# A change to a kernel

A Trainium2 kernel in Tile for eight cores. Each change is traced through the code before it is run; then its result is given, and at the end why.

## The inputs

The reference program's inputs, by name, type and shape, before any split over the cores:

~~~text
x: bfloat16 [8, 2048, 64]
adj: bfloat16 [2048, 2048]
L0_gnn_H: bfloat16 [2048, 64]
L0_gnn_W: bfloat16 [64, 64]
L0_gnn_W_ind: bfloat16 [64, 64]
L0_gnn_a_node: bfloat16 [64]
L0_gnn_a_gn: bfloat16 [64]
L0_gnn_a_ge: bfloat16 [64]
L0_gnn_fcW: bfloat16 [64, 128]
L0_gnn_fcb: bfloat16 [128]
L0_gnn_av: bfloat16 [128]
L1_gnn_W: bfloat16 [64, 64]
L2_gnn_node_embeddings: bfloat16 [2048, 16]
L2_gnn_weights_pool: bfloat16 [16, 4, 64, 64]
L2_gnn_bias_pool: bfloat16 [16, 64]
L3_gnn_intervention_value: bfloat16 [1, 64]
L3_gnn_W1: bfloat16 [64, 128]
L3_gnn_b1: bfloat16 [64]
L3_gnn_W2: bfloat16 [64, 64]
L3_gnn_b2: bfloat16 [64]
~~~

## The kernel

This version passes the check below. Parts that the changes do not touch are left out, as marked.

~~~python
import concourse.bass as bass
from concourse import mybir
BF = mybir.dt.bfloat16
F32 = mybir.dt.float32
I32 = mybir.dt.int32
ALU = mybir.AluOpType
ACTF = mybir.ActivationFunctionType
AX = mybir.AxisListType.X
G8 = [list(range(8))]
NEG = 1.0e9
EPS = 1e-5
NT = 8
CAP = 512
def input_shard_spec():
    return {}
def exchange(tc, dst, src, pattern, mode="repeat"):
    with tc.collective(replica_groups=G8, shared_outs=[dst], sems=1) as cc:
        (recv,) = cc.sems
        inc = cc.remote_dma_broadcast_einops(dst, src, remote_sem=recv, **{mode: pattern})
        cc.wait_inc(recv, inc, acquire=[dst])
def kernel(tc, ins, outs):
    nc = tc.nc
    V, S_, P_, T = nc.vector, nc.scalar, nc.gpsimd, nc.tensor
    pid = nc.sync.partition_id()
    from contextlib import ExitStack
    with ExitStack() as es:
        cst = es.enter_context(tc.sbuf_pool(name="cst", bufs=1))
        pp = es.enter_context(tc.psum_pool(name="pp", bufs=1))
        midctx = tc.sbuf_pool(name="mid", bufs=1, side="right")
        mid = midctx.__enter__()
        lw = es.enter_context(tc.sbuf_pool(name="lw", bufs=1))
        earlyctx = tc.sbuf_pool(name="early", bufs=1)
        ear = earlyctx.__enter__()
        cur = [mid]
        def e_(shape, dt=BF, name="e"):
            return ear.tile(shape, dt, name=name)
        wk = mid
        def c(shape, dt=BF, name="c"):
            return cur[0].tile(shape, dt, name=name)
        def k_(shape, dt=BF, name="k"):
            return cst.tile(shape, dt, name=name)
        def big(shape=[128, 512], dt=F32):
            return pp.tile(shape, dt, tag="big", bufs=4, name="big")
        def acc(shape=[128, 512], dt=F32):
            return pp.tile(shape, dt, tag="acc", bufs=2, name="acc")
        def sm(shape, dt=F32):
            return pp.tile(shape, dt, tag="sm", bufs=2, name="sm")
# ... lines 48 to 50 left out
        idf = k_([128, 128], F32, name="idf")
        V.memset(idf[:], 1.0)
        P_.affine_select(out=idf[:], in_=idf[:], compare_op=ALU.is_equal, fill=0.0, base=0,
                         pattern=[[-1, 128]], channel_multiplier=1)
        idb = k_([128, 128], name="idb")
        V.tensor_copy(out=idb[:], in_=idf[:])
        onesb = k_([128, 128], name="onesb")
        V.memset(onesb[:], 1.0)
        ub = c([128, 128], name="ub")
# ... lines 60 to 66 stand in the diff
        onesf = c([64, 128], F32, name="onesf")
        V.memset(onesf[:], 1.0)
        x = ins["x"]
        H = ins["L0_gnn_H"]
        emb = ins["L2_gnn_node_embeddings"]
        ld = nc.sync.dma_start
        hn = e_([128, 16, 64], name="hn")
        ld(out=hn[:], in_=H[:, :].rearrange("(p k) e -> p k e", k=16))
        w0 = c([64, 64], name="w0")
        S_.dma_start(out=w0[:], in_=ins["L0_gnn_W"][:, :])
        a3 = c([64, 3], name="a3")
        for i, k in enumerate(("L0_gnn_a_node", "L0_gnn_a_gn", "L0_gnn_a_ge")):
            S_.dma_start(out=a3[:, i:i + 1], in_=ins[k][:].rearrange("(p o) -> p o", o=1))
        xbe = e_([128, 16, 64], name="xbe")
        ld(out=xbe[:].rearrange("p k f -> p (k f)").unsqueeze(1),
# ... lines 82 to 84 left out
        fcb = c([128, 1], name="fcb")
        ld(out=fcb[:], in_=ins["L0_gnn_fcb"][:].rearrange("(p o) -> p o", o=1))
        av = c([128, 1], name="av")
        ld(out=av[:], in_=ins["L0_gnn_av"][:].rearrange("(p o) -> p o", o=1))
        adjl = ear.tile([128, 2, 2048], BF, tag="adjl", name="adjl")
        ld(out=adjl[:].rearrange("p t m -> p (t m)").unsqueeze(1),
           in_=ins["adj"][:, :].rearrange("(p r t) m -> p r (t m)", r=8, t=2)[:, bass.ds(pid, 1), :])
        hl = c([128, 2, 64], name="hl")
        ld(out=hl[:].rearrange("p t e -> p (t e)").unsqueeze(1),
           in_=H[:, :].rearrange("(p r t) e -> p r (t e)", r=8, t=2)[:, bass.ds(pid, 1), :])
        xl = c([128, 2, 8, 64], name="xl")
# ... lines 96 to 98 left out
        embn = k_([128, 16, 16], name="embn")
        ld(out=embn[:], in_=emb[:, :].rearrange("(p k) d -> p k d", k=16))
        embl = c([128, 2, 16], name="embl")
# ... lines 102 to 122 left out
        bpool = k_([16, 64], name="bpool")
# ... lines 124 to 128 left out
        def evac(i, out, in_):
            if i % 2:
                S_.copy(out=out, in_=in_)
            else:
                V.tensor_copy(out=out, in_=in_)
        def bdiag(src, name):
            o = c([128, 128], name=name)
            V.memset(o[:], 0.0)
            V.tensor_copy(out=o[0:64, 0:64], in_=src)
            V.tensor_copy(out=o[64:128, 64:128], in_=src)
            return o
        wext = c([65, 66], name="wext")
# ... lines 141 to 145 left out
        wad = c([128, 6], name="wad")
        V.memset(wad[:], 0.0)
        capt = e_([128, 16, 64], F32, name="capt")
        V.tensor_scalar(out=capt[:], in0=hn[:], scalar1=0.0, scalar2=3.0e38, op0=ALU.is_gt, op1=ALU.mult)
        ps = sm([64, 64], BF)
        T.transpose(out=ps[:], in_=w0[:], identity=idb[0:64, 0:64])
        wt2 = c([64, 2, 64], name="wt2")
        V.tensor_copy(out=wt2[:], in_=ps[:].unsqueeze(1).to_broadcast([64, 2, 64]))
        ps = sm([128, 3])
        T.matmul(ps[:], lhsT=wt2[:].rearrange("p a f -> p (a f)"), rhs=a3[:], start=True, stop=True)
        wa = c([128, 3], F32, name="wa")
        V.tensor_copy(out=wa[:], in_=ps[:])
        V.tensor_copy(out=wad[0:64, 0:1], in_=wa[0:64, 0:1])
        V.tensor_copy(out=wad[64:128, 1:2], in_=wa[64:128, 0:1])
        V.tensor_tensor(out=wad[0:64, 2:3], in0=wa[0:64, 0:1], in1=wad[0:64, 0:1], op=ALU.subtract)
        V.tensor_tensor(out=wad[64:128, 3:4], in0=wa[64:128, 0:1], in1=wad[64:128, 1:2], op=ALU.subtract)
        V.tensor_copy(out=wad[0:64, 4:5], in_=wa[0:64, 1:2])
        V.tensor_copy(out=wad[64:128, 5:6], in_=wa[64:128, 1:2])
        xT2 = e_([128, 8, 128], name="xT2")
        ps = big([128, 8, 128], BF)
        for j in range(8):
            T.transpose(out=ps[:, j, :], in_=xbe[:, 2 * j:2 * j + 2, :].rearrange("p k f -> p (k f)"), identity=idb[:])
        V.tensor_copy(out=xT2[:, 0:4], in_=ps[:, 0:4])
        S_.copy(out=xT2[:, 4:8], in_=ps[:, 4:8])
        ps = sm([128, 16])
        for j in range(8):
            for g in range(2):
                T.matmul(ps[:, 2 * j:2 * j + 2], lhsT=xT2[:, j, :], rhs=wad[:, 2 * g:2 * g + 2], start=(g == 0), stop=(g == 1))
        sraw = c([128, 16], F32, name="sraw")
# ... lines 175 to 180 stand in the diff
        mx = c([128, 64], F32, name="mx")
        V.tensor_reduce(out=mx[:], in_=L[:].rearrange("p k e -> p e k"), axis=AX, op=ALU.max)
        adjTl = lw.tile([128, 16, 256], BF, tag="adjTl", name="adjTl")
        adjT = k_([128, 8, 16, 256], name="adjT")
        def adj_tr(h):
            ps = big([128, 2, 256], BF)
            for k2 in range(2):
                k = h * 2 + k2
                for t in range(2):
                    T.transpose(out=ps[:, k2, t * 128:t * 128 + 128], in_=adjl[:, t, k::16], identity=idb[:])
            S_.copy(out=adjTl[:, h * 2:h * 2 + 2, :], in_=ps[:])
        ps = sm([64, 128])
        T.transpose(out=ps[:], in_=mx[:], identity=idf[:])
        m64 = c([64, 1], F32, name="m64")
        V.tensor_reduce(out=m64[:], in_=ps[:], axis=AX, op=ALU.max)
        md = c([64, 64], F32, name="md")
# ... lines 197 to 219 stand in the diff
        V.tensor_reduce(out=cnt[:], in_=h01l[:], axis=AX, op=ALU.add)
        zz = c([128, 2], F32, name="zz")
        V.tensor_scalar(out=zz[:], in0=cnt[:], scalar1=0.0, scalar2=None, op0=ALU.is_equal)
        nz = c([128, 2], BF, name="nz")
        V.tensor_scalar(out=nz[:], in0=cnt[:], scalar1=0.0, scalar2=None, op0=ALU.is_gt)
        heff = e_([128, 2, 64], F32, name="heff")
        V.tensor_tensor(out=heff[:], in0=h01l[:], in1=zz[:].unsqueeze(2).to_broadcast([128, 2, 64]), op=ALU.max)
        V.scalar_tensor_tensor(out=cnt[:], in0=zz[:], scalar=64.0, in1=cnt[:], op0=ALU.mult, op1=ALU.add)
        cntb = c([128, 2], name="cntb")
# ... lines 229 to 244 stand in the diff
        V.tensor_scalar(out=aggf[:], in0=ps[:, 0:64], scalar1=rden[:], scalar2=None, op0=ALU.mult)
        ex = c([64, 64], F32, name="ex")
        S_.activation(out=ex[:], in_=aggf[:], func=ACTF.Exp)
        V.tensor_scalar(out=payf[0:64, 32:33], in0=ps[:, 65:66], scalar1=rden[:], scalar2=None, op0=ALU.mult)
        V.tensor_copy(out=pay[0:64, 0:64], in_=aggf[:])
# ... lines 250 to 257 stand in the diff
                for k in range(16):
                    for h in range(2):
                        T.matmul(ps[h * 64:h * 64 + 64, :], lhsT=xs[:, 2 * j + h, k, :], rhs=adjTl[:, k, :],
                                 start=(k == 0), stop=(k == 15))
                    if k % 4 == 3:
                        if k == 15:
                            S_.copy(out=xiT[:, j, :], in_=ps[:])
                        yield
        indg = ind_chunks()
        def fill(n=1):
            for _ in range(n):
                next(indg, None)
        for h in range(4, 8):
# ... lines 271 to 276 stand in the diff
        T.matmul(ps[:], lhsT=fcw2[0:64, :], rhs=heT[:], start=True, stop=True)
        incl = e_([128, 2, 64], F32, name="incl")
        for t in range(2):
            V.tensor_tensor_scan(out=incl[:, t, :], data0=onesb[:, 0:64], data1=heff[:, t, :], initial=base[:, t:t + 1],
                                 op0=ALU.mult, op1=ALU.add)
        iq = e_([128, 2, 64], I32, name="iq")
        V.tensor_scalar(out=iq[:], in0=incl[:], scalar1=-1.0, scalar2=None, op0=ALU.add)
# ... lines 284 to 294 stand in the diff
                T.matmul(ps[:, t:t + 1], lhsT=adjTl[:, k, t * 128:t * 128 + 128], rhs=onesb[:, 0:1],
                         start=(k == 0), stop=(k == 15))
        V.tensor_copy(out=payf[:, 34:36], in_=ps[:])
# ... lines 298 to 303 stand in the diff
                dst = adjT[:, :, q * 4:q * 4 + 4, :].rearrange("p r k c -> p r (k c)")
                inc = cc.remote_dma_broadcast_einops(
                    dst, adjTl[:, q * 4:q * 4 + 4, :].rearrange("p k c -> p (k c)"), remote_sem=cc.sems[q],
                    repeat="R p f -> S p R f")
                cc.wait_inc(cc.sems[q], inc, acquire=[dst])
            inc = cc.remote_dma_broadcast_einops(aggf32[:], payf[:], remote_sem=cc.sems[4], repeat="R p f -> S p R f")
            cc.wait_inc(cc.sems[4], inc, acquire=[aggf32[:]])
# ... lines 311 to 350 stand in the diff
        ps = big([128, NT, 128], BF)
        for j in range(NT):
            T.transpose(out=ps[:, j, :], in_=OE[:, j, :], identity=idb[:])
        V.tensor_copy(out=OET[:], in_=ps[:])
        S_.mul(out=OEN[:], in_=ps[:], mul=-1.0)
        nzp = c([128, NT], F32, name="nzp")
        ps = sm([128, NT])
        for j in range(NT):
# ... lines 359 to 364 stand in the diff
        lgl = c([128, 2, 8], name="lgl")
        V.tensor_tensor(out=lgl[:], in0=aggf32[:, :, 32:34].rearrange("p b i -> p i b"), in1=lgh[:], op=ALU.subtract)
        agb, seh, agl, sel = lgh[:, 0, :], lgh[:, 1, :], lgl[:, 0, :], lgl[:, 1, :]
        ps = sm([128, NT, 8])
        for j in range(NT):
            T.matmul(ps[:, j, :], lhsT=SS[:, j, :], rhs=hgl[:, j // 4, :], start=True, stop=False)
            T.matmul(ps[:, j, :], lhsT=OET[:, j, :], rhs=agb, start=False, stop=False)
            T.matmul(ps[:, j, :], lhsT=OET[:, j, :], rhs=agl, start=False, stop=True)
# ... lines 373 to 403 stand in the diff
        zps, uus = {}, {}
        def pd(j):
            dp = big([128, 8, 64])
            T.matmul(dp[:], lhsT=SS[:, j, :], rhs=hloc[:, j // 4, :], start=True, stop=False)
            T.matmul(dp[:], lhsT=OEN[:, j, :], rhs=agr, start=False, stop=True)
            zps[j] = wk.tile([128, 8, 64], BF, tag="zp", bufs=2, name="zp")
            V.tensor_tensor(out=zps[j][:], in0=dp[:], in1=bc(beta, j), op=ALU.mult)
        def pz(j):
            ap_ = big([128, 8, 64])
            T.matmul(ap_[:], lhsT=OET[:, j, :], rhs=agr, start=True, stop=False)
            T.matmul(ap_[:], lhsT=idb[:], rhs=zps[j][:], start=False, stop=True)
            ee = wk.tile([128, 8, 64], BF, tag="ee", bufs=2, name="ee")
            S_.activation(out=ee[:], in_=ap_[:], func=ACTF.Exp)
            rr = wk.tile([128, 8, 64], BF, tag="rr", bufs=2, name="rr")
            S_.activation(out=rr[:], in_=ap_[:], func=ACTF.Relu)
            zps[j] = ee, rr
        def pq(j):
            ee, rr = zps[j]
            qq = wk.tile([128, 8, 64], BF, tag="qq", bufs=2, name="qq")
            V.scalar_tensor_tensor(out=qq[:], in0=ee[:], scalar=1.0, in1=rr[:], op0=ALU.min, op1=ALU.add)
            uu = wk.tile([128, 8, 64], BF, tag="uu", bufs=3, name="uu")
            V.scalar_tensor_tensor(out=uu[:], in0=qq[:], scalar=-1.0, in1=bc(wgt, j), op0=ALU.add, op1=ALU.mult)
            uus[j] = uu
        def pn(j):
            t = j // 4
            T.matmul(num[t][:], lhsT=ST[:, j, :], rhs=uus[j][:], start=(j % 4 == 0), stop=(j % 4 == 3))
            if j % 4 == 3:
                V.tensor_tensor(out=gg[:, t, :].rearrange("p (b f) -> p b f", b=8), in0=num[t][:],
                                in1=rdn[:, t, :].unsqueeze(2).to_broadcast([128, 8, 64]), op=ALU.mult)
        wibd = bdiag(wi[:], "wibd")
        fcz = c([128, 2, 128], name="fcz")
        V.memset(fcz[:], 0.0)
        V.tensor_copy(out=fcz[0:64, 0], in_=fcw2[0:64, :])
        V.tensor_copy(out=fcz[64:128, 1], in_=fcw2[0:64, :])
        scs = c([128, 2, 2, 8], F32, name="scs")
        mean = c([128, 2], name="mean")
# ... lines 440 to 461 stand in the diff
        xlc = xl
        v4 = lambda a: a[:].rearrange("p t (b f) -> p t b f", b=8)
        bc8 = lambda a: a.unsqueeze(2).to_broadcast([128, 8, 64])
        xm = c([128, 2, 8], F32, name="xm")
        im = c([128, 2, 8], F32, name="im")
        gm = c([128, 2, 8], F32, name="gm")
        def x_mean():
            ps = sm([128, 2, 8])
            for t in range(2):
                for j in range(4):
                    T.matmul(ps[:, t, 2 * j:2 * j + 2], lhsT=xlT[:, j, t * 128:t * 128 + 128], rhs=mean[:], start=True, stop=True)
            V.tensor_copy(out=xm[:], in_=ps[:])
            for t in range(2):
                P_.tensor_tensor(out=xlc[:, t], in0=xl[:, t], in1=bc8(xm[:, t, :]), op=ALU.subtract)
        def industry(t):
            ps = big()
            for j in range(4):
# ... lines 479 to 492 stand in the diff
            P_.tensor_tensor(out=xlc[:, t], in0=xlc[:, t], in1=ggc[:, t], op=ALU.add)
            V.tensor_tensor(out=cc_[:, t, :], in0=scs[:, 0, t, :], in1=psc[:, 0, :], op=ALU.subtract)
            S_.activation(out=cc_[:, t, :], in_=cc_[:, t, :], func=ACTF.Tanh, scale=0.5)
            V.tensor_scalar(out=cc_[:, t, :], in0=cc_[:, t, :], scalar1=0.5, scalar2=0.5, op0=ALU.mult, op1=ALU.add)
# ... lines 497 to 503 stand in the diff
            for i in range(4):
                T.transpose(out=ps[:, i * 128:i * 128 + 128], in_=embn[:, q * 4 + i, :], identity=idb[:])
            evac(q, embT[:, q * 512:q * 512 + 512], ps[:])
        elT = c([16, 256], name="elT")
        ps = sm([16, 256], BF)
        for t in range(2):
            T.transpose(out=ps[:, t * 128:t * 128 + 128], in_=embl[:, t, :], identity=idb[:])
        V.tensor_copy(out=elT[:], in_=ps[:])
        aptTl = lw.tile([128, 16, 256], BF, tag="adjTl", name="aptTl")
        apl = ear.tile([128, 2, 2048], BF, tag="adjl", name="apl")
        ast = {}
        def apt_mm(t):
            m4 = c([128, 4], F32, name="m4_%d" % t)
            gps = [acc(), acc(), big(), big()]
            for q in range(4):
                T.matmul(gps[q][:], lhsT=elT[:, t * 128:t * 128 + 128], rhs=embT[:, q * 512:q * 512 + 512], start=True, stop=True)
                V.tensor_reduce(out=m4[:, q:q + 1], in_=gps[q][:], axis=AX, op=ALU.max)
            nm = c([128, 1], F32, name="nm%d" % t)
            V.tensor_reduce(out=nm[:], in_=m4[:], axis=AX, op=ALU.max)
            V.tensor_scalar(out=nm[:], in0=nm[:], scalar1=0.0, scalar2=-1.0, op0=ALU.max, op1=ALU.mult)
            ast[t] = gps, nm
        def apt_exp(t):
            gps, nm = ast[t]
            enm = c([128, 1], F32, name="enm%d" % t)
            S_.activation(out=enm[:], in_=nm[:], func=ACTF.Exp)
            ep = ear.tile([128, 4, 512], BF, tag="ep", name="ep")
            for q in range(4):
                S_.activation(out=ep[:, q, :], in_=gps[q][:], func=ACTF.Exp, bias=nm[:])
            ast[t] = ep, enm
        def apt_nrm(t):
            ep, enm = ast[t]
            ssum = c([128, 1], F32, name="ssum%d" % t)
            V.tensor_scalar(out=ep[:], in0=ep[:], scalar1=enm[:], scalar2=0.0, op0=ALU.max, op1=ALU.add,
                            accum_out=ssum[:])
            rs = c([128, 1], F32, name="rs%d" % t)
            V.reciprocal(out=rs[:], in_=ssum[:])
            V.tensor_scalar(out=apl[:, t, :], in0=ep[:].rearrange("p q c -> p (q c)"), scalar1=rs[:], scalar2=None, op0=ALU.mult)
        def apt_tr(h):
            ps = big([128, 2, 256], BF)
            for k2 in range(2):
                k = h * 2 + k2
# ... lines 545 to 583 stand in the diff
        V.tensor_scalar(out=onec[:], in0=cc_[:, 1, 0:1], scalar1=0.0, scalar2=1.0, op0=ALU.mult, op1=ALU.add)
        epst = k_([128, 1], F32, name="epst")
        V.tensor_scalar(out=epst[:], in0=onec[:], scalar1=EPS, scalar2=None, op0=ALU.mult)
        x1l = mid.tile([128, 8, 2, 64], BF, tag="hloc", name="x1l")
        for t in range(2):
            norm(nc, wk, epst, dds[t], x1l[:, :, t, :], 8)
        x1 = k_([128, 16, 64], name="x1")
        with tc.collective(replica_groups=G8, shared_outs=[x1[:]], sems=1, stream="x1") as cc:
            dst = x1[:].rearrange("p (r t) f -> p r (t f)", t=2)
            inc = cc.remote_dma_broadcast_einops(dst, x1l[:].rearrange("p b t f -> p b (t f)"), remote_sem=cc.sems[0],
                                                 rearrange="R p S f -> S p R f")
            cc.wait_inc(cc.sems[0], inc, acquire=[dst])
# ... lines 596 to 598 left out
        def tr64(src, name, dup=True):
            ps = sm([64, 64], BF)
            T.transpose(out=ps[:], in_=src, identity=idb[0:64, 0:64])
            o = k_([128 if dup else 64, 64], name=name)
# ... lines 603 to 606 left out
        def center(ap, shape, name, out):
            m = k_(shape[:-1], F32, name=name)
            V.tensor_reduce(out=m[:], in_=ap, axis=AX, op=ALU.add)
            V.tensor_scalar(out=m[:], in0=m[:], scalar1=-1.0 / 64, scalar2=None, op0=ALU.mult)
            P_.tensor_tensor(out=out, in0=ap, in1=m[:].unsqueeze(len(shape) - 1).to_broadcast(shape), op=ALU.add)
# ... lines 612 to 615 left out
        V.tensor_copy(out=degA[:], in_=aggf32[:, :, 34:36])
        dinv = k_([128, 16], F32, name="dinv")
        S_.activation(out=dinv[:], in_=degA[:].rearrange("p r t -> p (r t)"), func=ACTF.Sqrt, bias=onec[:])
        V.reciprocal(out=dinv[:], in_=dinv[:])
        embf = k_([128, 16, 16], F32, name="embf")
        V.tensor_copy(out=embf[:], in_=embn[:])
        def tapp(ps, lhs, ch, k0, k1, last=True):
# ... lines 623 to 640 left out
        y1 = k_([128, 16, 64], name="y1")
        for ch in range(4):
            V.tensor_tensor(out=y1[:, 4 * ch:4 * ch + 4, :], in0=x1[:, 4 * ch:4 * ch + 4, :],
                            in1=dinv[:, 4 * ch:4 * ch + 4].unsqueeze(2).to_broadcast([128, 4, 64]), op=ALU.mult)
        a12 = k_([128, 16, 2, 64], name="a12")
        apx = k_([128, 16, 2, 64], name="apx")
        y1k = lambda k: y1[:, k, :]
        def app1(ch):
            ps = big()
            tapp(ps, y1k, ch, 0, 16, False)
            for i in range(4):
                h = i % 2
                T.matmul(ps[h * 64:h * 64 + 64, i * 128:i * 128 + 128], lhsT=y1k(4 * ch + i), rhs=idb[:],
                         start=False, stop=(i >= 2))
            return tev(ps)
        def post1(ch, uT):
            ps = acc([128, 4, 64])
            for i in range(4):
                pmm(ps, i, uT, i * 128, w1c[:], True, True)
            z = lw.tile([128, 4, 64], F32, tag="z", bufs=2, name="z")
            cs = slice(4 * ch, 4 * ch + 4)
# ... lines 662 to 667 stand in the diff
        u[1] = app1(1)
        post1(0, u[0])
        for h in range(4):
            apt_tr(h)
        u[2] = app1(2)
# ... lines 673 to 678 stand in the diff
        weT = tr64(w31[:, 64:128], "weT")
        w2T = tr64(w32[:], "w2T", False)
        w2c = k_([64, 64], name="w2c")
# ... lines 682 to 689 stand in the diff
        m2T = k_([128, 64], name="m2T")
        V.tensor_copy(out=m2T[0:64, :], in_=ps[:, 0:64])
        V.tensor_copy(out=m2T[64:128, :], in_=ps[:, 0:64])
        m1T = k_([64, 64], name="m1T")
        V.tensor_copy(out=m1T[:], in_=ps[:, 64:128])
        ps = sm([1, 128])
        T.matmul(ps[:, 0:64], lhsT=b2col[:], rhs=weT[0:64, :], start=True, stop=True)
        T.matmul(ps[:, 64:128], lhsT=b2col[:], rhs=wvT[:], start=True, stop=True)
        wrow = k_([1, 128], F32, name="wrow")
        V.tensor_copy(out=wrow[:], in_=ps[:])
        V.tensor_tensor(out=wrow[:, 64:128], in0=wrow[:, 64:128], in1=b1row[:], op=ALU.add)
        rst = k_([128, 3, 64], name="rst")
        V.memset(rst[:], 0.0)
        V.tensor_copy(out=rst[0:64, 0], in_=wvT[:])
        V.tensor_copy(out=rst[96:97, 0], in_=b1row[:])
        V.tensor_copy(out=rst[0:64, 1], in_=m1T[:])
        V.tensor_copy(out=rst[64:65, 1], in_=wrow[:, 0:64])
        V.tensor_copy(out=rst[96:97, 1], in_=wrow[:, 64:128])
        V.tensor_copy(out=rst[0:64, 2], in_=w2c[:])
        V.tensor_copy(out=rst[96:97, 2], in_=b2c[:])
        ps = sm([16, 128])
        T.transpose(out=ps[:], in_=degA[:].rearrange("p r t -> p (r t)"), identity=idf[:])
        degT = k_([16, 128], name="degT")
        V.tensor_copy(out=degT[:], in_=ps[:])
        degd = nc.dram_tensor("degd", [16, 128], BF)
        nc.sync.dma_start(out=degd[:, :], in_=degT[:])
        V.tensor_tensor(out=praw[64:128, 1], in0=praw[64:128, 1], in1=praw[64:128, 0], op=ALU.subtract)
# ... lines 717 to 748 stand in the diff
        def ev(i, out, in_):
            if i % 2:
                S_.copy(out=out, in_=in_)
            else:
                V.tensor_copy(out=out, in_=in_)
        pa1 = [big([128, 4, 64]) for _ in range(4)]
# ... lines 755 to 764 left out
        for ch in range(4):
            P_.tensor_tensor(out=xb2[:, 4 * ch:4 * ch + 4, :], in0=apx[:, 4 * ch:4 * ch + 4, 1, :],
                             in1=eb[:, 4 * ch:4 * ch + 4, :], op=ALU.add)
        pkA = c([128, 2048], name="pkA")
        pkB = c([128, 2048], name="pkB")
        def pack(dst, src, ch):
            ps = sm([128, 512], BF)
            for i in range(4):
                T.transpose(out=ps[:, i * 128:i * 128 + 128], in_=src[:, 4 * ch + i].rearrange("p a f -> p (a f)"), identity=idb[:])
            ev(ch + 1, dst[:, ch * 512:ch * 512 + 512], ps[:])
# ... lines 775 to 832 left out
        V.tensor_copy(out=v0[:], in_=x3[:, 0, :])
        V.tensor_copy(out=v0[0:1, :], in_=iv[:])
        vk = lambda k: v0[:] if k == 0 else x3[:, k, :]
        outS = aptp.tile([128, 8, 16, 64], BF, tag="aptT", name="outS")
# ... lines 837 to 845 left out
        def post3(s, ch, uT, hN):
            src, dst = hTs[s % 2], hTs[(s + 1) % 2]
# ... lines 848 to 865 left out
        def fin(ch):
# ... lines 867 to 872 left out
            dst = outS[:, :, 4 * ch:4 * ch + 4, :].rearrange("p b k f -> p b (k f)")
            inc = co.remote_dma_broadcast_einops(dst, xo[:, 4 * ch:4 * ch + 4, :].rearrange("p k f -> p (k f)"),
                                                 remote_sem=co.sems[ch], repeat="R p f -> S p R f")
            co.wait_inc(co.sems[ch], inc, acquire=[dst])
# ... lines 877 to 881 left out
        before = [lambda: ds(14), lambda: ds(15)]
        cctx = None
        for s in range(3):
            hN = wk.tile([128, 16, 64], BF, tag="hN", bufs=2, name="hN") if s < 2 else None
            if s == 2:
                cctx = tc.collective(replica_groups=G8, shared_outs=[outS[:]], sems=4, stream="out")
# ... lines 888 to 935 left out
def norm(nc, wk, epst, z, out, n, mul=None):
# ... lines 937 to 941 left out
    nc.vector.reciprocal(out=v[:], in_=v[:])
    (mul or nc.vector).tensor_tensor(out=out, in0=z[:], in1=v[:].unsqueeze(2).to_broadcast([128, n, 64]), op=ALU.mult)
~~~

## The check

Each version is built for the chip and then run in the instruction-level simulator with its race detector on. The run must end, and the outputs must be finite and agree with the reference within bounds. A version can fail by a data race, a semaphore race, a deadlock, NaN or inf, wrong values, a read of memory that it has not written, or a refusal by the build. The simulator fills memory that was never written with NaN and refuses most reads of bytes that still belong to an earlier tile. Tile gives a tile its slot at its first write; tiles of one tag take their slots in the order in which the code first writes them, while other ready work may be reordered; a deadlock over slots is found when the kernel is built.

## Change 1, to the kernel above

~~~diff
--- before.py
+++ after.py
@@ -60,7 +60,7 @@
         V.memset(ub[:], 1.0)
         P_.affine_select(out=ub[:], in_=ub[:], compare_op=ALU.is_gt, fill=0.0, base=0,
                          pattern=[[1, 128]], channel_multiplier=-1)
-        iof = e_([128, CAP], F32, name="iof")
+        iof = ear.tile([128, CAP], F32, tag="ep", name="iof")
         P_.iota(iof[:], pattern=[[1, CAP]], base=0, channel_multiplier=0, allow_small_or_imprecise_dtypes=True)
         pid1 = c([128, 1], F32, name="pid1")
         P_.iota(pid1[:], pattern=[[1, 1]], base=1, channel_multiplier=1, allow_small_or_imprecise_dtypes=True)
@@ -175,6 +175,7 @@
         V.tensor_copy(out=sraw[:], in_=ps[:])
         sA = c([128, 16], F32, name="sA")
         V.scalar_tensor_tensor(out=sA[:], in0=sraw[:], scalar=0.2, in1=sraw[:], op0=ALU.mult, op1=ALU.max)
+        wbd = bdiag(w0[:], "wbd")
         L = capt
         V.scalar_tensor_tensor(out=L[:], in0=capt[:], scalar=-NEG, in1=sA[:].unsqueeze(2).to_broadcast([128, 16, 64]),
                                op0=ALU.add, op1=ALU.min)
@@ -197,23 +198,6 @@
         V.tensor_scalar(out=md[:], in0=idf[0:64, 0:64], scalar1=m64[:], scalar2=None, op0=ALU.mult)
         psm = sm([128, 64])
         T.matmul(psm[:], lhsT=onesf[:], rhs=md[:], start=True, stop=True)
-        adj_tr(0)
-        adj_tr(1)
-        V.tensor_copy(out=wext[0:64, 0:64], in_=w0[:])
-        V.tensor_copy(out=wext[0:64, 65:66], in_=wa[0:64, 2:3])
-        pA = e_([128, 16, 64], name="pA")
-        for q in range(2):
-            qs = slice(8 * q, 8 * q + 8)
-            V.tensor_tensor(out=L[:, qs], in0=L[:, qs], in1=psm[:].unsqueeze(1).to_broadcast([128, 8, 64]), op=ALU.subtract)
-            S_.activation(out=pA[:, qs], in_=L[:, qs], func=ACTF.Exp)
-        adj_tr(2)
-        adj_tr(3)
-        psA = sm([128, 64])
-        for k in range(16):
-            T.matmul(psA[0:64, :], lhsT=xbe[:, k, :], rhs=pA[:, k, :], start=(k == 0), stop=(k == 15))
-            T.matmul(psA[64:128, :], lhsT=onesb[:, 0:64], rhs=pA[:, k, :], start=(k == 0), stop=(k == 15))
-        fcbf = c([128, 1], F32, name="fcbf")
-        V.tensor_copy(out=fcbf[:], in_=fcb[:])
         h01l = e_([128, 2, 64], F32, name="h01l")
         V.tensor_scalar(out=h01l[:], in0=hl[:], scalar1=0.0, scalar2=None, op0=ALU.is_gt)
         cnt = c([128, 2], F32, name="cnt")
@@ -229,16 +213,47 @@
         V.tensor_copy(out=cntb[:], in_=cnt[:])
         nbl = c([128, 2, 64], name="nbl")
         V.tensor_scalar(out=nbl[:], in0=heff[:], scalar1=-1.0, scalar2=NEG, op0=ALU.add, op1=ALU.mult)
-        ps = sm([128, 2])
-        T.matmul(ps[:], lhsT=ub[:], rhs=cntb[:], start=True, stop=True)
+        psb = sm([128, 2])
+        T.matmul(psb[:], lhsT=ub[:], rhs=cntb[:], start=True, stop=True)
+        adj_tr(0)
+        adj_tr(1)
+        V.tensor_copy(out=wext[0:64, 0:64], in_=w0[:])
+        V.tensor_copy(out=wext[0:64, 65:66], in_=wa[0:64, 2:3])
+        pA = e_([128, 16, 64], name="pA")
+        for q in range(2):
+            qs = slice(8 * q, 8 * q + 8)
+            V.tensor_tensor(out=L[:, qs], in0=L[:, qs], in1=psm[:].unsqueeze(1).to_broadcast([128, 8, 64]), op=ALU.subtract)
+            S_.activation(out=pA[:, qs], in_=L[:, qs], func=ACTF.Exp)
         base = c([128, 2], F32, name="base")
-        V.tensor_copy(out=base[:], in_=ps[:])
+        V.tensor_copy(out=base[:], in_=psb[:])
         end = c([128, 2], F32, name="end")
         V.tensor_tensor(out=end[:], in0=base[:], in1=cnt[:], op=ALU.add)
+        SS = c([128, NT, 128], name="SS")
+        for t in range(2):
+            t2 = ear.tile([128, CAP], BF, tag="t2", name="t2")
+            V.tensor_scalar(out=t2[:], in0=iof[:], scalar1=end[:, t:t + 1], scalar2=None, op0=ALU.is_ge)
+            V.scalar_tensor_tensor(out=SS[:, t * 4:t * 4 + 4, :].rearrange("p j s -> p (j s)"), in0=iof[:],
+                                   scalar=base[:, t:t + 1], in1=t2[:], op0=ALU.is_ge, op1=ALU.subtract)
+        adj_tr(2)
+        adj_tr(3)
+        psA = sm([128, 64])
+        for k in range(16):
+            T.matmul(psA[0:64, :], lhsT=xbe[:, k, :], rhs=pA[:, k, :], start=(k == 0), stop=(k == 15))
+            T.matmul(psA[64:128, :], lhsT=onesb[:, 0:64], rhs=pA[:, k, :], start=(k == 0), stop=(k == 15))
+        fcbf = c([128, 1], F32, name="fcbf")
+        V.tensor_copy(out=fcbf[:], in_=fcb[:])
+        xlT = c([128, 4, 256], name="xlT")
+        xiT = c([128, 4, 256], name="xiT")
         axT = c([65, 64], name="axT")
         V.tensor_copy(out=axT[:], in_=psA[0:65, :])
         ps = sm([64, 66])
         T.matmul(ps[:], lhsT=axT[:], rhs=wext[:], start=True, stop=True)
+        psx = big([128, 4, 256], BF)
+        for j in range(4):
+            for t in range(2):
+                T.transpose(out=psx[:, j, t * 128:t * 128 + 128], in_=xl[:, t, 2 * j:2 * j + 2, :], identity=idb[:])
+        for hh in range(2):
+            evac(hh, xlT[:, 2 * hh:2 * hh + 2], psx[:, 2 * hh:2 * hh + 2])
         rden = c([64, 1], F32, name="rden")
         V.reciprocal(out=rden[:], in_=ps[:, 64:65])
         aggf = c([64, 64], F32, name="aggf")
@@ -250,8 +265,6 @@
         V.tensor_scalar(out=ex[:], in0=ex[:], scalar1=1.0, scalar2=-1.0, op0=ALU.min, op1=ALU.add)
         he = c([64, 64], name="he")
         V.scalar_tensor_tensor(out=he[:], in0=aggf[:], scalar=0.0, in1=ex[:], op0=ALU.max, op1=ALU.add)
-        xlT = c([128, 4, 256], name="xlT")
-        xiT = c([128, 4, 256], name="xiT")
         def ind_chunks():
             for j in range(4):
                 ps = big([128, 256])
@@ -271,6 +284,16 @@
             adj_tr(h)
         ps = sm([64, 64], BF)
         T.transpose(out=ps[:], in_=he[:], identity=idb[0:64, 0:64])
+        hloc = mid.tile([128, 2, 512], BF, tag="hloc", name="hloc")
+        hgl = c([128, 2, 8], name="hgl")
+        psg = sm([128, 2, 8])
+        for t in range(2):
+            psh = big()
+            for j in range(4):
+                T.matmul(psh[:, j * 128:j * 128 + 128], lhsT=xlT[:, j, t * 128:t * 128 + 128], rhs=wbd[:], start=True, stop=True)
+                T.matmul(psg[:, t, 2 * j:2 * j + 2], lhsT=xlT[:, j, t * 128:t * 128 + 128], rhs=wad[:, 4:6], start=True, stop=True)
+            S_.copy(out=hloc[:, t, :], in_=psh[:])
+        V.tensor_copy(out=hgl[:], in_=psg[:])
         heT = c([64, 64], name="heT")
         V.tensor_copy(out=heT[:], in_=ps[:])
         ps = sm([128, 64])
@@ -284,11 +307,22 @@
         V.tensor_scalar(out=iq[:], in0=iq[:], scalar1=127, scalar2=None, op0=ALU.bitwise_and)
         qm = c([128, 2, 64], name="qm")
         V.scalar_tensor_tensor(out=qm[:], in0=iq[:], scalar=1.0, in1=heff[:], op0=ALU.add, op1=ALU.mult)
+        ST = c([128, NT, 128], name="ST")
+        pst = big([128, NT, 128], BF)
+        for j in range(NT):
+            T.transpose(out=pst[:, j, :], in_=SS[:, j, :], identity=idb[:])
+        S_.copy(out=ST[:], in_=pst[:])
         thA = c([128, 64], name="thA")
         S_.activation(out=thA[:], in_=ps[:], func=ACTF.Tanh, bias=fcbf[:])
         ps = sm([64, 1])
         T.matmul(ps[:], lhsT=thA[:], rhs=av[:], start=True, stop=True)
         V.tensor_copy(out=payf[0:64, 33:34], in_=ps[:])
+        pso = sm([128, NT, 64])
+        for j in range(NT):
+            T.matmul(pso[:, j, :], lhsT=SS[:, j, :], rhs=qm[:, j // 4, :], start=True, stop=True)
+        OE = mid.tile([128, NT, 128], BF, tag="OE", name="OE")
+        P_.memset(OE[:, :, 64:128], 0.0)
+        V.tensor_scalar(out=OE[:, :, 0:64], in0=pso[:], scalar1=pid1[:], scalar2=None, op0=ALU.is_equal)
         ps = sm([128, 2])
         for t in range(2):
             for k in range(16):
@@ -298,6 +332,7 @@
         rdeg = c([128, 2], F32, name="rdeg")
         V.tensor_scalar(out=rdeg[:], in0=payf[:, 34:36], scalar1=1.0, scalar2=None, op0=ALU.max)
         V.reciprocal(out=rdeg[:], in_=rdeg[:])
+        fill(4)
         aggf32 = k_([128, 8, 36], F32, name="aggA")
         with tc.collective(replica_groups=G8, shared_outs=[aggf32[:], adjT[:]], sems=5) as cc:
             def adjq(q):
@@ -311,40 +346,6 @@
             for q in range(4):
                 adjq(q)
         aggA = aggf32[:].rearrange("p b f -> p (b f)").bitcast(BF).rearrange("p (b f) -> p b f", b=8)
-        SS = c([128, NT, 128], name="SS")
-        for t in range(2):
-            t2 = ear.tile([128, CAP], BF, tag="t2", name="t2")
-            V.tensor_scalar(out=t2[:], in0=iof[:], scalar1=end[:, t:t + 1], scalar2=None, op0=ALU.is_ge)
-            V.scalar_tensor_tensor(out=SS[:, t * 4:t * 4 + 4, :].rearrange("p j s -> p (j s)"), in0=iof[:],
-                                   scalar=base[:, t:t + 1], in1=t2[:], op0=ALU.is_ge, op1=ALU.subtract)
-        ps = big([128, 4, 256], BF)
-        for j in range(4):
-            for t in range(2):
-                T.transpose(out=ps[:, j, t * 128:t * 128 + 128], in_=xl[:, t, 2 * j:2 * j + 2, :], identity=idb[:])
-        for hh in range(2):
-            evac(hh, xlT[:, 2 * hh:2 * hh + 2], ps[:, 2 * hh:2 * hh + 2])
-        wbd = bdiag(w0[:], "wbd")
-        ST = c([128, NT, 128], name="ST")
-        ps = big([128, NT, 128], BF)
-        for j in range(NT):
-            T.transpose(out=ps[:, j, :], in_=SS[:, j, :], identity=idb[:])
-        S_.copy(out=ST[:], in_=ps[:])
-        ps = sm([128, NT, 64])
-        for j in range(NT):
-            T.matmul(ps[:, j, :], lhsT=SS[:, j, :], rhs=qm[:, j // 4, :], start=True, stop=True)
-        OE = mid.tile([128, NT, 128], BF, tag="OE", name="OE")
-        P_.memset(OE[:, :, 64:128], 0.0)
-        V.tensor_scalar(out=OE[:, :, 0:64], in0=ps[:], scalar1=pid1[:], scalar2=None, op0=ALU.is_equal)
-        hloc = mid.tile([128, 2, 512], BF, tag="hloc", name="hloc")
-        hgl = c([128, 2, 8], name="hgl")
-        psg = sm([128, 2, 8])
-        for t in range(2):
-            ps = big()
-            for j in range(4):
-                T.matmul(ps[:, j * 128:j * 128 + 128], lhsT=xlT[:, j, t * 128:t * 128 + 128], rhs=wbd[:], start=True, stop=True)
-                T.matmul(psg[:, t, 2 * j:2 * j + 2], lhsT=xlT[:, j, t * 128:t * 128 + 128], rhs=wad[:, 4:6], start=True, stop=True)
-            S_.copy(out=hloc[:, t, :], in_=ps[:])
-        V.tensor_copy(out=hgl[:], in_=psg[:])
         fill(2)
         OET = c([128, NT, 128], name="OET")
         OEN = c([128, NT, 128], name="OEN")
@@ -359,6 +360,17 @@
             T.matmul(ps[:, j:j + 1], lhsT=SS[:, j, :], rhs=nz[:, j // 4:j // 4 + 1], start=True, stop=True)
         V.tensor_copy(out=nzp[:], in_=ps[:])
         fill(4)
+        embT = e_([16, 2048], name="embT")
+        for q in range(4):
+            ps = big([16, 512], BF)
+            for i in range(4):
+                T.transpose(out=ps[:, i * 128:i * 128 + 128], in_=embn[:, q * 4 + i, :], identity=idb[:])
+            evac(q, embT[:, q * 512:q * 512 + 512], ps[:])
+        elT = c([16, 256], name="elT")
+        ps = sm([16, 256], BF)
+        for t in range(2):
+            T.transpose(out=ps[:, t * 128:t * 128 + 128], in_=embl[:, t, :], identity=idb[:])
+        V.tensor_copy(out=elT[:], in_=ps[:])
         agr = aggA[:, :, 0:64]
         lgh = c([128, 2, 8], name="lgh")
         V.tensor_copy(out=lgh[:], in_=aggf32[:, :, 32:34].rearrange("p b i -> p i b"))
@@ -373,31 +385,6 @@
         beta = c([128, NT, 8], F32, name="beta")
         S_.activation(out=beta[:], in_=ps[:], func=ACTF.Tanh, scale=0.5)
         V.tensor_scalar(out=beta[:], in0=beta[:], scalar1=0.5, scalar2=0.5, op0=ALU.mult, op1=ALU.add)
-        sd = c([128, 8, 64], name="sd")
-        V.tensor_tensor(out=sd[:], in0=idb[:, 0:64].unsqueeze(1).to_broadcast([128, 8, 64]),
-                        in1=seh.unsqueeze(2).to_broadcast([128, 8, 64]), op=ALU.mult)
-        mng = c([128, 2, 8], name="mng")
-        for t in range(2):
-            ps = big([128, 8, 64])
-            T.matmul(ps[:], lhsT=onesb[:], rhs=sd[:], start=True, stop=False)
-            T.matmul(ps[:], lhsT=idb[:], rhs=nbl[:, t, :].unsqueeze(1).to_broadcast([128, 8, 64]), start=False, stop=True)
-            V.tensor_reduce(out=mng[:, t, :], in_=ps[:], axis=AX, op=ALU.max, negate=True)
-        wgt = c([128, NT, 8], F32, name="wgt")
-        wgb = c([128, NT, 8], name="wgb")
-        ps = sm([128, NT, 8])
-        for j in range(NT):
-            T.matmul(ps[:, j, :], lhsT=SS[:, j, :], rhs=mng[:, j // 4, :], start=True, stop=False)
-            T.matmul(ps[:, j, :], lhsT=OET[:, j, :], rhs=seh, start=False, stop=False)
-            T.matmul(ps[:, j, :], lhsT=OET[:, j, :], rhs=sel, start=False, stop=True)
-        V.tensor_tensor(out=wgt[:], in0=ps[:], in1=nzp[:].unsqueeze(2).to_broadcast([128, NT, 8]), op=ALU.mult)
-        S_.activation(out=wgt[:], in_=wgt[:], func=ACTF.Exp)
-        V.tensor_copy(out=wgb[:], in_=wgt[:])
-        psd = sm([128, 2, 8])
-        for t in range(2):
-            for j in range(4):
-                T.matmul(psd[:, t, :], lhsT=ST[:, 4 * t + j, :], rhs=wgb[:, 4 * t + j, :], start=(j == 0), stop=(j == 3))
-        rdn = c([128, 2, 8], F32, name="rdn")
-        V.reciprocal(out=rdn[:], in_=psd[:])
         num = [acc([128, 8, 64]) for _ in range(2)]
         gg = c([128, 2, 512], name="gg")
         bc = lambda a, j: a[:, j, :].unsqueeze(2).to_broadcast([128, 8, 64])
@@ -440,22 +427,26 @@
         V.memset(mean[:], 0.0)
         V.memset(mean[0:64, 0:1], 1.0 / 64)
         V.memset(mean[64:128, 1:2], 1.0 / 64)
-        def scores(si, src, t):
-            ps = big([128, 4, 128], BF)
+        def scores(src, t):
+            ps = sm([128, 4, 128], BF)
             for j in range(4):
                 T.transpose(out=ps[:, j, :], in_=src[:, t, j * 128:j * 128 + 128], identity=idb[:])
             TT = wk.tile([128, 4, 128], BF, tag="TT", bufs=2, name="TT")
             S_.copy(out=TT[:], in_=ps[:])
+            yield
+            ths = []
+            for h in range(2):
+                pss = sm([128, 512])
+                T.matmul(pss[:], lhsT=fcz[:, h, :], rhs=TT[:], start=True, stop=True)
+                th = wk.tile([128, 4, 128], BF, tag="th", bufs=4, name="th")
+                S_.activation(out=th[:], in_=pss[:].rearrange("p (a b) -> p a b", a=4), func=ACTF.Tanh, bias=fcbf[:])
+                ths.append(th)
+            yield
             psc = sm([128, 2, 8])
             for j in range(4):
                 T.matmul(psc[:, 1, 2 * j:2 * j + 2], lhsT=TT[:, j, :], rhs=mean[:], start=True, stop=True)
-            for h in range(2):
-                pss = big()
-                T.matmul(pss[:], lhsT=fcz[:, h, :], rhs=TT[:], start=True, stop=True)
-                th = wk.tile([128, 4, 128], BF, tag="th", bufs=2, name="th")
-                S_.activation(out=th[:], in_=pss[:].rearrange("p (a b) -> p a b", a=4), func=ACTF.Tanh, bias=fcbf[:])
-                for j in range(4):
-                    T.matmul(psc[:, 0, 2 * j + h:2 * j + h + 1], lhsT=th[:, j, :], rhs=av[:], start=True, stop=True)
+                for h in range(2):
+                    T.matmul(psc[:, 0, 2 * j + h:2 * j + h + 1], lhsT=ths[h][:, j, :], rhs=av[:], start=True, stop=True)
             return psc
         ind = c([128, 2, 512], name="ind")
         indc = c([128, 2, 8, 64], name="indc")
@@ -479,14 +470,15 @@
                 T.matmul(ps[:, j * 128:j * 128 + 128], lhsT=xiT[:, j, t * 128:t * 128 + 128], rhs=wibd[:], start=True, stop=True)
             S_.mul(out=ind[:, t, :], in_=ps[:], mul=rdeg[:, t:t + 1])
         def ind_scores(t):
-            psc = scores(0, ind, t)
+            psc = yield from scores(ind, t)
             V.tensor_copy(out=scs[:, 0, t, :], in_=psc[:, 0, :])
             V.tensor_copy(out=im[:, t, :], in_=psc[:, 1, :])
             P_.tensor_tensor(out=indc[:, t], in0=v4(ind)[:, t], in1=bc8(im[:, t, :]), op=ALU.subtract)
         ggc = mid.tile([128, 2, 8, 64], BF, tag="OE", name="ggc")
         cc_ = c([128, 2, 8], F32, name="cc_")
+        dds = {}
         def gg_scores(t):
-            psc = scores(1, gg, t)
+            psc = yield from scores(gg, t)
             V.tensor_copy(out=gm[:, t, :], in_=psc[:, 1, :])
             V.tensor_tensor(out=ggc[:, t], in0=v4(gg)[:, t], in1=bc8(gm[:, t, :]), op=ALU.subtract)
             V.tensor_tensor(out=indc[:, t], in0=indc[:, t], in1=ggc[:, t], op=ALU.subtract)
@@ -497,7 +489,7 @@
             dd = wk.tile([128, 8, 64], F32, tag="dd", bufs=2, name="dd")
             V.tensor_tensor(out=dd[:], in0=indc[:, t], in1=bc8(cc_[:, t, :]), op=ALU.mult)
             V.tensor_tensor(out=dd[:], in0=dd[:], in1=xlc[:, t], op=ALU.add)
-            return dd
+            dds[t] = dd
         embT = e_([16, 2048], name="embT")
         for q in range(4):
             ps = big([16, 512], BF)
@@ -545,39 +537,59 @@
                 for t in range(2):
                     T.transpose(out=ps[:, k2, t * 128:t * 128 + 128], in_=apl[:, t, k * 128:k * 128 + 128], identity=idb[:])
             evac(h, aptTl[:, h * 2:h * 2 + 2, :], ps[:])
+        sd = c([128, 8, 64], name="sd")
+        V.tensor_tensor(out=sd[:], in0=idb[:, 0:64].unsqueeze(1).to_broadcast([128, 8, 64]),
+                        in1=seh.unsqueeze(2).to_broadcast([128, 8, 64]), op=ALU.mult)
         pd(0)
         pd(1)
+        mng = c([128, 2, 8], name="mng")
+        for t in range(2):
+            ps = big([128, 8, 64])
+            T.matmul(ps[:], lhsT=onesb[:], rhs=sd[:], start=True, stop=False)
+            T.matmul(ps[:], lhsT=idb[:], rhs=nbl[:, t, :].unsqueeze(1).to_broadcast([128, 8, 64]), start=False, stop=True)
+            V.tensor_reduce(out=mng[:, t, :], in_=ps[:], axis=AX, op=ALU.max, negate=True)
+        fill(4)
+        pz(0)
+        wgt = c([128, NT, 8], F32, name="wgt")
+        wgb = c([128, NT, 8], name="wgb")
+        ps = sm([128, NT, 8])
+        for j in range(NT):
+            T.matmul(ps[:, j, :], lhsT=SS[:, j, :], rhs=mng[:, j // 4, :], start=True, stop=False)
+            T.matmul(ps[:, j, :], lhsT=OET[:, j, :], rhs=seh, start=False, stop=False)
+            T.matmul(ps[:, j, :], lhsT=OET[:, j, :], rhs=sel, start=False, stop=True)
+        V.tensor_tensor(out=wgt[:], in0=ps[:], in1=nzp[:].unsqueeze(2).to_broadcast([128, NT, 8]), op=ALU.mult)
+        S_.activation(out=wgt[:], in_=wgt[:], func=ACTF.Exp)
+        V.tensor_copy(out=wgb[:], in_=wgt[:])
+        psd = sm([128, 2, 8])
+        for t in range(2):
+            for j in range(4):
+                T.matmul(psd[:, t, :], lhsT=ST[:, 4 * t + j, :], rhs=wgb[:, 4 * t + j, :], start=(j == 0), stop=(j == 3))
+        rdn = c([128, 2, 8], F32, name="rdn")
+        V.reciprocal(out=rdn[:], in_=psd[:])
+        fill(16)
+        industry(0)
+        industry(1)
         x_mean()
+        g0, g1 = ind_scores(0), ind_scores(1)
+        g2 = gg_scores(0)
         for j in range(NT):
-            pz(j)
+            if j:
+                pz(j)
             if j + 2 < NT:
                 pd(j + 2)
             pq(j)
             if j:
                 pn(j - 1)
-            if j < 5:
-                fill(2)
-            if j == 4:
-                industry(0)
-                industry(1)
-                ind_scores(0)
-            if j == 5:
-                dd0 = None
-                ind_scores(1)
+            if j < 3:
+                next(g0, None)
+                next(g1, None)
+            if j >= 4:
+                next(g2, None)
         pn(NT - 1)
-        dds = [gg_scores(0)]
-        dds.append(gg_scores(1))
-        embT = e_([16, 2048], name="embT")
-        for q in range(4):
-            ps = big([16, 512], BF)
-            for i in range(4):
-                T.transpose(out=ps[:, i * 128:i * 128 + 128], in_=embn[:, q * 4 + i, :], identity=idb[:])
-            evac(q, embT[:, q * 512:q * 512 + 512], ps[:])
-        elT = c([16, 256], name="elT")
-        ps = sm([16, 256], BF)
-        for t in range(2):
-            T.transpose(out=ps[:, t * 128:t * 128 + 128], in_=embl[:, t, :], identity=idb[:])
-        V.tensor_copy(out=elT[:], in_=ps[:])
+        for _ in g2:
+            pass
+        for _ in gg_scores(1):
+            pass
         apt_mm(0)
         apt_exp(0)
         onec = k_([128, 1], F32, name="onec")
@@ -662,6 +674,14 @@
             V.tensor_tensor(out=z[:], in0=ps[:], in1=dinv[:, cs].unsqueeze(2).to_broadcast([128, 4, 64]), op=ALU.mult)
             V.tensor_tensor(out=z[:], in0=z[:], in1=x1[:, cs, :], op=ALU.add)
             norm(nc, lw, epst, z, apx[:, cs, 1, :], 4)
+        bpc = k_([16, 64], name="bpc")
+        center(bpool[:].unsqueeze(1), [16, 1, 64], "bpm", bpc[:].unsqueeze(1))
+        eb = k_([128, 16, 64], name="eb")
+        for h in range(2):
+            ps = sm([128, 8, 64])
+            for i in range(8):
+                T.matmul(ps[:, i, :], lhsT=embT[:, (8 * h + i) * 128:(8 * h + i) * 128 + 128], rhs=bpc[:], start=True, stop=True)
+            S_.copy(out=eb[:, 8 * h:8 * h + 8, :], in_=ps[:])
         u = {}
         u[0] = app1(0)
         apt_nrm(1)
@@ -673,6 +693,18 @@
         post1(1, u[1])
         for h in range(4, 8):
             apt_tr(h)
+        earlyctx.__exit__(None, None, None)
+        midctx.__exit__(None, None, None)
+        aptp = es.enter_context(tc.sbuf_pool(name="aptp", bufs=1, reuse_waits="tile"))
+        aptT = aptp.tile([128, 8, 16, 256], BF, tag="aptT", name="aptT")
+        with tc.collective(replica_groups=G8, shared_outs=[aptT[:]], sems=4, stream="apt") as cc:
+            for q in range(4):
+                dst = aptT[:, :, q * 4:q * 4 + 4, :].rearrange("p r k c -> p r (k c)")
+                inc = cc.remote_dma_broadcast_einops(
+                    dst, aptTl[:, q * 4:q * 4 + 4, :].rearrange("p k c -> p (k c)"), remote_sem=cc.sems[q],
+                    repeat="R p f -> S p R f")
+                cc.wait_inc(cc.sems[q], inc, acquire=[dst])
+        cur[0] = wk = es.enter_context(tc.sbuf_pool(name="late", bufs=1, side="right", reuse_waits="tile"))
         u[3] = app1(3)
         post1(2, u[2])
         wvT = tr64(w31[:, 0:64], "wvT", False)
@@ -682,8 +714,6 @@
         center(w2T[:].unsqueeze(1), [64, 1, 64], "w2m", w2c[:].unsqueeze(1))
         b2c = k_([1, 64], name="b2c")
         center(b2row[:].unsqueeze(1), [1, 1, 64], "b2m", b2c[:].unsqueeze(1))
-        bpc = k_([16, 64], name="bpc")
-        center(bpool[:].unsqueeze(1), [16, 1, 64], "bpm", bpc[:].unsqueeze(1))
         ps = sm([64, 128])
         T.matmul(ps[:, 0:64], lhsT=w32[:], rhs=weT[0:64, :], start=True, stop=True)
         T.matmul(ps[:, 64:128], lhsT=w32[:], rhs=wvT[:], start=True, stop=True)
@@ -717,32 +747,14 @@
         V.tensor_scalar(out=praw[64:128, 0], in0=praw[64:128, 0], scalar1=2.0, scalar2=None, op0=ALU.mult)
         pw = praw
         center(praw[:].rearrange("p q d o -> p (q d) o"), [128, 32, 64], "pwm", pw[:].rearrange("p q d o -> p (q d) o"))
-        eb = k_([128, 16, 64], name="eb")
-        for h in range(2):
-            ps = sm([128, 8, 64])
-            for i in range(8):
-                T.matmul(ps[:, i, :], lhsT=embT[:, (8 * h + i) * 128:(8 * h + i) * 128 + 128], rhs=bpc[:], start=True, stop=True)
-            S_.copy(out=eb[:, 8 * h:8 * h + 8, :], in_=ps[:])
         m0.__exit__(None, None, None)
-        earlyctx.__exit__(None, None, None)
-        midctx.__exit__(None, None, None)
-        aptp = es.enter_context(tc.sbuf_pool(name="aptp", bufs=1, reuse_waits="tile"))
-        aptT = aptp.tile([128, 8, 16, 256], BF, tag="aptT", name="aptT")
-        with tc.collective(replica_groups=G8, shared_outs=[aptT[:]], sems=4, stream="apt") as cc:
-            for q in range(4):
-                dst = aptT[:, :, q * 4:q * 4 + 4, :].rearrange("p r k c -> p r (k c)")
-                inc = cc.remote_dma_broadcast_einops(
-                    dst, aptTl[:, q * 4:q * 4 + 4, :].rearrange("p k c -> p (k c)"), remote_sem=cc.sems[q],
-                    repeat="R p f -> S p R f")
-                cc.wait_inc(cc.sems[q], inc, acquire=[dst])
-        cur[0] = wk = es.enter_context(tc.sbuf_pool(name="late", bufs=1, side="right", reuse_waits="tile"))
         PE = mybir.EngineType.PE
         ms = tc.manual_schedule(engines={PE})
         ms.__enter__()
         hTs = [c([128, 2048], name="hTx%d" % i) for i in range(2)]
         for hTx in hTs:
-            V.memset(hTx[64:128, :], 0.0)
-            V.memset(hTx[96:97, :], 1.0)
+            P_.memset(hTx[64:128, :], 0.0)
+            P_.memset(hTx[96:97, :], 1.0)
             nc.sync.dma_start(out=hTx[64:65, :], in_=degd[:, :].rearrange("(o a) b -> o (a b)", o=1))
         x2k = lambda k: apx[:, k, 1, :]
         a1k = lambda k: a12[:, k, 0, :]
~~~

### Trace

1. The diff in order:
 - `iof` moves to `ear` tag "ep"; `wbd` is built before `L`.
 - `h01l` to `nbl` now precede `adj_tr(0)`; the `ub` product gets the name `psb` (tag "sm").
 - `SS`, `xlT`, `hloc`/`hgl`, `ST` and `OE` move ahead of the first collective, as does a new `fill(4)`.
 - An extra `embT`/`elT` block comes before `agr`; the late one goes.
 - `scores` becomes a generator with "sm" PSUM tiles and "th" bufs=4.
 - `sd`, `mng`, `wgt` and `rdn` move behind `pd(0)`, `pd(1)`; the `pz`/`pq`/`pn` loop drives `g0`, `g1`, `g2`; `dds` becomes a dict.
 - `bpc`/`eb` precede `app1(0)`; the exits of `ear` and `mid`, the `aptT` collective and the late pool move before `app1(3)`. `m0.__exit__` stays behind.
 - Two memsets of `hTx` go to GPSIMD.

2. Tag "ep". `iof` is 512 x 4 = 2048 B; `ep` is 4 x 512 x 2 = 4096 B, one slot. Could `ep` need the slot while `iof` is still to be read? The readers of `iof` are the two trips building `SS`, now early; `ep` is first written in `apt_exp(0)`. `iof` is released long before.

3. "sm" (two slots) in the early part. `psm` is written, then `psb`: both slots are full. The next "sm" tile is `psA`. Before it, the code has both subtractions of `psm` and `V.tensor_copy(out=base[:], in_=psb[:])`. `adj_tr` uses "big". No cycle: neither release needs `psA`.

4. Next, `psA`, then `ps = sm([64, 66])`, read by `rden`, `aggf` and `payf`. `psx` is a separate name on "big", so the later reads of `ps` are not rebound. Then `ps` for `he` and `psg` fill both slots; `psh` is "big". `hgl` frees `psg`, `heT` frees `ps`, and only then comes `ps = sm([128, 64])`. `pst` does not rebind that `ps` before `thA` reads it. `pso` is followed by its only reader, the `OE` compare, on the Vector engine, which may read PSUM; the GPSIMD memset of `OE` is in SBUF.

5. Who writes the moved reads? `SS` reads `base`, `end`, `iof`, all above. `ST` reads `SS`. `hloc` and `hgl` read `xlT` (two `evac` halves above), `wbd` and `wad[:, 4:6]` (copied from `wa` earlier). `OE` reads `qm`, written just before `ST`, and `pid1`. Everything is written under those names first.

6. `fill`. One trip of `j` has four yields, 16 in all. `adj_tr(0..7)` is complete before `fill(4)`, so `adjTl` is whole. Steps: 4 (j=0 done), 2 (j=1 half), 4 (j=1 done, j=2 half), 4 (j=2 done, j=3 half), 16 (the 16th step copies `xiT[:, 3]`, then exhaustion). `industry` follows, so `xiT` is complete.

7. Does the half-open `big` of j=2 starve the four slots? While it is held, `embT` takes four big tiles in turn, then `pd(0)`, `pd(1)`, and two for `mng`. Each has its reader directly after it and needs nothing from the chunk; three free slots suffice. The earlier half-open chunk j=1 sees only the `OET` tile, plus `nzp` on "sm". The two accumulation halves lie in different partition quadrants, which the Trainium skill's PSUM page says are independent.

8. Generators. Each `scores` has two yields, so three `next` calls end it. `g0`, `g1` get j=0,1,2: finished, so `scs[:, 0]`, `im`, `indc` are issued for both t. `g2` gets j=4..7 and finishes at j=6. Does its first step read `gg[:, 0]` before it exists? At j=4, `pn(3)` runs first and writes `gg[:, 0, :]`; then `next(g2, None)`. `gg_scores(1)` follows `pn(7)`. `dds[0]` and `dds[1]` are both set, and `for _ in g2` finds nothing left.

9. Slots inside the generators. j=0: `g0` and `g1` each take an "sm" and copy it to `TT` (two of two). j=1: four `pss` in turn, each freed by its Tanh; four "th" of four. j=2: each `psc` reads `TT` and `ths`, then is copied out. `g2`'s `TT` needs `g0`'s, whose last reader was issued at j=2. With only two "th" slots, the four live tiles would have cycled; bufs=4 closes that. Growth is 2 x 1024 B, about what the `iof` change returns.

10. Loop tags. `pz(0)` is now before the loop and reads `zp` 0; at j=0 `pd(2)` takes that slot. `pq(0)` reads `wgt`, now defined. At j=1 `pz(1)` takes the second `ee`; at j=2 `pq(0)`'s reads are past. At j=7 no `pd`; `pn(6)`, then `pn(7)`. `rdn` precedes `pn(3)`. `num` holds both "acc" slots until `pn(7)`; `apt_mm` comes afterwards.

11. `embT` exists twice under one name with bufs=1. The first is only written, so its release follows its `evac` copies; the second is then written and is the one `apt_mm` and `eb` read. `elT` is alike. No stale read.

12. Early pool exit. The last printed readers of `ear`: `eb` reads `embT`, moved above; `apt_nrm(1)` and `apt_tr(4..7)` precede the exit. For `mid`: `x1l` is the source of an earlier collective, with the new pools under `reuse_waits="tile"`. `post1` takes `z` and its norm scratch from `lw`, which stays open. But `post1(2, u[2])` now follows the exit while `u[2]` was made before: is that tile in `mid`? `tev` is in left-out lines, so this cannot be settled. Likewise the line that makes `m0` is left out; no printed line takes a tile from it.

13. `aptT` is 8 x 16 x 256 x 2 = 65536 B; peers write it through `shared_outs`, with waits on `cc.sems[q]`. The source `aptTl` is filled by the `apt_tr` calls above it.

14. `hTx` on GPSIMD: memset rows 64..127, then row 96, then a DMA to row 64. The Trainium skill's GPSIMD page says each core serves its own 16 partitions: row 96 belongs to one core in both memsets; the overlap of the two memsets and the DMA overlap on row 64 are dependencies on a named tile that Tile orders.

15. Weighing: no printed line shows a missing writer, an unordered pair or a slot cycle. The riskiest access is `u[2]` across the exit, then `m0`; neither has a printed failing line. Next is the interleaved `scores`, closed by "th" bufs=4 and by `pn(3)` before `g2`. The forecast is a pass, with some weight on a refusal or bad read at the pool exit.

Verdict before the run: it passes the check (chance of passing: 73 in 100).

### Result

The version passed the check.

## Why change 1 passed

A near version read memory that it had not written, or went out of bounds:

~~~text
concourse.bass_interp.WorkerFailure: Worker process crashed during simulation: 1 (exit code 1), 2 (exit code 1), 3 (exit code 1), 4 (exit code 1), 5 (exit code 1), 6 (exit code 1), 7 (exit code 1), 8 (exit code 1)
Worker 1 raised RuntimeError: Attempt to read data for sbuf tensor xiT_356 (id: 66) accessed memory that's uninitialized
(The other workers' errors are in this exception's `raised`, and on stderr.)
~~~

From that version to this one:

~~~diff
--- before.py
+++ after.py
@@ -333,4 +333,5 @@
         V.tensor_scalar(out=rdeg[:], in0=payf[:, 34:36], scalar1=1.0, scalar2=None, op0=ALU.max)
         V.reciprocal(out=rdeg[:], in_=rdeg[:])
+        fill(4)
         aggf32 = k_([128, 8, 36], F32, name="aggA")
         with tc.collective(replica_groups=G8, shared_outs=[aggf32[:], adjT[:]], sems=5) as cc:
@@ -566,5 +567,5 @@
         rdn = c([128, 2, 8], F32, name="rdn")
         V.reciprocal(out=rdn[:], in_=psd[:])
-        fill(4)
+        fill(16)
         industry(0)
         industry(1)
~~~

The easiest place to break was `xiT`. It is filled by a generator that advances only when `fill` is called: one trip of `j` has four yields, so four trips need 16 steps, and `S_.copy(out=xiT[:, j, :], in_=ps[:])` runs only at `k == 15`, in the fourth step of each trip. `industry(t)` multiplies `xiT[:, j, ...]` for all four `j`, so all 16 steps must be written before `industry(0)`. The old kernel had `fill(2)`, `fill(4)` and five `fill(2)` in the loop: exactly 16. The change deletes those five.

The near version had `fill(2)`, `fill(4)`, `fill(4)` after `mng` and `fill(4)` before `industry(0)`: 14 steps. It stopped halfway through `j = 3`, `xiT[:, 3]` never had a writer, and the simulator named `xiT_356` as uninitialized. The message does not name the slice; `xiT[:, 3]` is the likely one.

Here the calls are 4, 2, 4, 4 and 16, and `next(indg, None)` ignores the surplus. By count `fill(16)` alone would close it, as would the added `fill(4)` alone with 18 steps; neither was run. The rule comes from the code: a Python generator issues no instruction that is not stepped.

The trace in hindsight. The forecast was right. Step 6 decided it, by counting the steps to the copy of `xiT[:, 3]` before `industry`.

Four steps are false. Step 1 puts `sd` behind `pd(0)` and `pd(1)`; the diff writes it ahead of `pd(0)`, and only `mng`, `wgt` and `rdn` come behind. Step 7 counts four "big" tiles for `embT` while the chunk of j=2 is held; both `embT` blocks fall in that stretch, so there are eight, each still read directly after it is written. Step 10: "`num` holds both "acc" slots until `pn(7)`"; `num[0]` has its last reader in `pn(3)`, so only `num[1]` lasts to `pn(7)`. Step 14: "row 96 belongs to one core in both memsets"; counted from the operand's start, row 96 is core 2's in the memset from 64 and core 0's in the memset from 96.

Step 12 rested on left-out lines for `u[2]` and `m0`. The pass settles both doubts for the simulator. It does not settle them on a chip, which was not run.

To carry over. When calls that step a generator of instructions are moved or deleted, add up every step issued before the first reader of its last output and compare the total with the number of yields ahead of that output's write, plus one.
